# A change to a kernel

A Trainium2 kernel in raw Bass. Each change is traced through the code before it is run; then its result is given, and at the end why.

## The inputs

From the reference program:

~~~python
kernel_name = 'mk_xattn_ffn_d1_seqx_r4_c09d8c'
~~~

The reference program's inputs, by name, type and shape:

~~~text
x: float32 [8, 100, 256]
ctx_1024: float32 [8, 361, 256]
L0_ffn_ln1_g: float32 [256]
L0_ffn_ln1_b: float32 [256]
L0_ffn_attn_w: float32 [256, 256]
L0_ffn_ln2_g: float32 [256]
L0_ffn_ln2_b: float32 [256]
L0_ffn_gate_w: float32 [8, 256]
L0_ffn_gate_proj: float32 [8, 1024, 256]
L0_ffn_up_proj: float32 [8, 1024, 256]
L0_ffn_down_proj: float32 [8, 256, 1024]
~~~

## The kernel

This version passes the check below. Parts that the changes do not touch are left out, as marked.

~~~python
from contextlib import ExitStack
import concourse.bass as bass
from concourse import mybir
F32 = mybir.dt.float32
BF16 = mybir.dt.bfloat16
U32 = mybir.dt.uint32
I32 = mybir.dt.int32
ALU = mybir.AluOpType
ACT = mybir.ActivationFunctionType
AX_X = mybir.AxisListType.X
NB = 8
J = 100
NI = 361
H = 256
HC = H // 128
F = 1024
FC = F // 128
NE = 8
BR = 25
KB = 16
NK = -(-NI // BR)
CB = 4
CR = CB * BR
NC = -(-NI // CR)
ROWS = [min(CR, NI - c * CR) for c in range(NC)]
BLOCKS = [min(CB, NK - c * CB) for c in range(NC)]
# ... lines 27 to 32 stand in the diff
TOP = 2
# ... lines 34 to 41 stand in the diff
        def sb(name, shape, dt=F32):
            return stack.enter_context(nc.sbuf_tensor(name, shape, dt))
        def sem(name):
            return stack.enter_context(nc.semaphore(name))
# ... lines 46 to 52 stand in the diff
        shared = sb("shared", [128, W * (BR + 1) * 2])
        trail = sb("trail", [128, W, 2 * BR + 1], BF16)
        stage = sb("stage", [128, NC, NB, J])
        ctxn = sb("ctxn", [128, NC, NB, H])
        xs = sb("xs", [128, NB, H])
        xn = sb("xn", [128, NB, H])
        xT = sb("xT", [128, HC, NB, J])
        attn_w = sb("attn_w", [128, HC, H])
        gate_w = sb("gate_w", [128, HC, NE])
        ln_w = sb("ln_w", [128, 4, HC])
        ident = sb("ident", [128, 128])
# ... lines 64 to 73 stand in the diff
        step_in = sb("step_in", [128, 2, 2 * BR], BF16)
        top = sb("top", [128, NB, 8])
        logit = sb("logit", [128, NB, NE])
        topi = sb("topi", [128, NB, 8], U32)
        topf = sb("topf", [128, NB, 2])
        tops = sb("tops", [128, NB, 2])
# ... lines 80 to 82 left out
        before = sb("before", [128, ST], BF16)
# ... lines 84 to 89 left out
        ends = sb("ends", [128, NE])
        base = sb("base", [128, NE])
        place = sb("place", [128, NB, NE])
# ... lines 93 to 98 stand in the diff
        wrap = sb("wrap", [128, 2, NT])
# ... lines 100 to 107 stand in the diff
        row_in = flat[:, 2048:2560].rearrange("p (q h) -> p q h", q=2)
        flat = big[:, :, :].rearrange("p r w -> p (r w)")
# ... lines 110 to 116 stand in the diff
        xsq = cost[:, :, :].rearrange("p s r -> p (s r)")[:, BR + 1:BR + 1 + HC * NB * J].rearrange(
            "p (c b j) -> p c b j", c=HC, b=NB)
        bb = xn[0:CR, :, :].rearrange("p b h -> p (b h)")[:, 0:NB * J].rearrange("p (h n) -> p h n", h=2)
        half = shared[:, :].bitcast(BF16)
        NA = W * (BR + 1) * 2
# ... lines 122 to 130 stand in the diff
        s_cn = [sem(f"ctx_n_loaded{c}") for c in range(NC)]
        s_small = sem("small_loaded")
        s_w = [sem(f"expert_loaded{i}") for i in range(RING)]
        s_pool = sem("constants_ready")
        s_v = sem("vector_step")
        s_var = sem("variances_ready")
        s_std = sem("std_ready")
        s_norm = sem("normed_ready")
        s_tr = sem("transposed")
        s_trc = sem("transposed_copied")
# ... lines 141 to 146 left out
        s_skew = [sem(f"distances_skewed{c}") for c in range(NC)]
        s_rows = [sem(f"distance_rows_stored{c}") for c in range(NC)]
        s_prow = [sem(f"path_rows_stored{c}") for c in range(NC)]
        s_back = sem("path_steps")
        s_path = sem("path_copied")
# ... lines 152 to 162 stand in the diff
        s_sig = sem("gate_weights")
        s_gu = sem("gate_up_ready")
        s_silu = sem("silu_ready")
        s_hid = sem("hidden_ready")
        s_ht = sem("hidden_turned")
# ... lines 168 to 191 stand in the diff
        def _(sp):
            sp.dma_start(xs[0:J, :, :], x).then_inc(s_x, 16)
            for c in range(NC):
                n, o = ROWS[c], HC * NB * c * CR
                sp.dma_start(shared[:, o:o + HC * NB * n], ctx_t[:, o:o + HC * NB * n]).then_inc(s_ct[c], 16)
                sp.dma_start(ctxn[0:n, c, :, :], ctx_n[c * CR:c * CR + n, :, :]).then_inc(s_cn[c], 16)
            sp.dma_start(attn_w[:, :, :], attn_t).then_inc(s_small, 16)
            sp.dma_start(gate_w[:, :, :], gate_t).then_inc(s_small, 16)
            sp.dma_start(ln_w[:, :, :], ln).then_inc(s_small, 16)
            sp.wait_ge(s_pool, POOL_EARLY)
            for c in range(NC):
                sp.wait_ge(s_rows[c], 16)
# ... lines 204 to 207 left out
            def load_expert(e):
                r = weights[:, e % RING, :]
                n = HC * F
                sp.dma_start(r[:, 0:n], gate_proj[e]).then_inc(s_w[e % RING], 16)
                sp.dma_start(r[:, n:2 * n], up_proj[e]).then_inc(s_w[e % RING], 16)
# ... lines 213 to 236 stand in the diff
                sp.wait_ge(s_down, last_tile * 2 + 1)
                load_expert(e)
                sp.wait_ge(s_w[e % RING], 48 * (e // RING + 1))
                sp.sem_inc(s_ready, 1)
        @block.gpsimd
        def _(pool):
            pool.memset(ident[:, :], 0.0).then_inc(s_pool, 1)
            pool.memset(eps[:, :], EPS).then_inc(s_pool, 1)
            pool.wait_ge(s_pool, 2)
            pool.affine_select(out=ident[:, :], in_=ident[:, :], compare_op=ALU.not_equal, fill=1.0,
                               base=0, pattern=[[-1, 128]], channel_multiplier=1).then_inc(s_pool, 1)
            pool.memset(quarter[:, :], 0.25).then_inc(s_pool, 1)
            pool.memset(stage[:, NC - 1, :, :], 0.0).then_inc(s_pool, 1)
            pool.memset(big[:, :, :], BIG).then_inc(s_pool, 1)
            pool.memset(cost[:, 0, :], BIG).then_inc(s_pool, 1)
            pool.iota(iota_e[:, :], pattern=[[1, NE]], base=0, channel_multiplier=0,
                      allow_small_or_imprecise_dtypes=True).then_inc(s_pool, 1)
            pool.iota(steps[:, :], pattern=[[ST, MT]], base=0, channel_multiplier=0,
                      allow_small_or_imprecise_dtypes=True).then_inc(s_pool, 1)
            pool.iota(tile_no[:, :], pattern=[[1, NT]], base=0, channel_multiplier=0,
                      allow_small_or_imprecise_dtypes=True).then_inc(s_pool, 1)
# ... lines 258 to 300 stand in the diff
                    nc.scalar.activation(xT[:, c, G * h:G * h + G, :],
                                         bank[2 * c + h][:, 0:G * J].rearrange("p (b j) -> p b j", b=G),
                                         ACT.Copy, scale=-2.0).then_inc(s_trc, 1)
            def row_norms(c):
                act.wait_ge(s_cn[c], 16)
                for b in range(NB):
                    if c + b:
                        act.wait_ge(s_aa, c * NB + b)
                    nc.scalar.activation(sq[0:ROWS[c], :], ctxn[0:ROWS[c], c, b, :], ACT.Square,
                                         accum_out=aa[0:ROWS[c], c, b:b + 1]).then_inc(s_aa, 1)
            row_norms(0)
            for c in range(NC):
                if c + 1 < NC:
                    row_norms(c + 1)
                for h in range(2):
                    act.wait_ge(s_sqd, 2 * c + h + 1)
                    v = stage[0:ROWS[c], c, G * h:G * h + G, :]
                    nc.scalar.activation(v, v, ACT.Sqrt).then_inc(s_dist, 1)
                act.wait_ge(s_dist, 2 * c + 2)
                if c == NC - 1:
                    act.wait_ge(s_pool, POOL_EARLY)
                nr = BLOCKS[c] * BR
                act.dma_start(rows_out[c * CR:c * CR + nr, :, :], stage[0:nr, c, :, :]).then_inc(s_rows[c], 16)
            for s0, s1 in COPIES:
                act.wait_ge(s_back, W - s0)
# ... lines 326 to 352 stand in the diff
                act.wait_ge(s_gu, n + 1)
                if not isinstance(n, int) or n >= 2:
                    act.wait_ge(s_hid, n - 1)
                nc.scalar.activation(act_g[:, q, :], bank[q][:, :], ACT.Silu).then_inc(s_silu, 1)
            def copy_hidden(n, q):
                act.wait_ge(s_ht, n + 1)
                if not isinstance(n, int) or n >= 2:
# ... lines 360 to 378 stand in the diff
                tile(2 * i + 1, 1)
                tile(2 * i + 2, 0)
            silu(2 * NT - 1, 1)
# ... lines 382 to 384 left out
        def _(dve):
            done = [0]
            def link(ins):
# ... lines 388 to 408 stand in the diff
                    dve.wait_ge(s_trc, HC * h + c + 1)
                    v = xT[:, c, G * h:G * h + G, :]
                    nc.vector.tensor_tensor(xsq[:, c, G * h:G * h + G, :], v, v, ALU.mult).then_inc(s_xsq, 1)
            dve.wait_ge(s_pool, POOL_EARLY)
# ... lines 413 to 427 left out
            dve.wait_ge(s_pool, POOL_EARLY)
# ... lines 429 to 434 left out
            for s in range(W):
                if s % CB == 0 and s // CB < NC:
                    dve.wait_ge(s_skew[s // CB], 16 * BLOCKS[s // CB])
                nc.vector.stream_shuffle(cost[:, s + 1, 0:1], cost[:, s, BR:BR + 1],
                                         [(p & 16) | ((p - 1) & 15) for p in range(32)]).then_inc(s_v, 1)
                nc.vector.tensor_tensor(best[:, s % 2, :], cost[:, s, 0:BR], cost[:, s, 1:BR + 1], ALU.min).then_inc(s_v, 1)
# ... lines 441 to 444 left out
            dve.wait_ge(s_pool, POOL_ALL)
# ... lines 446 to 461 left out
            for s in reversed(range(W)):
                if s < W - 1:
                    nc.vector.stream_shuffle(trail[:, s, 0:1], trail[:, s + 1, 2 * BR:2 * BR + 1], down).then_inc(s_v, 1)
                    t = trail[:, s + 1, 0:2]
                    pair = bass.AP(tensor=t.tensor, offset=t.offset, ap=[list(t.ap[0]), [2, BR], [2, 2]])
                    nc.vector.tensor_tensor(step0.rearrange("p (r t) -> p r t", t=2), pair,
                                            goes[:, s + 1, 0:BR, :], ALU.mult).then_inc(s_v, 1)
                    done[0] += 2
                    dve.wait_ge(s_v, done[0])
                nc.vector.tensor_tensor_scan(trail[:, s, 1:2 * BR + 1],
# ... lines 472 to 510 stand in the diff
            link(last)
            for b in range(NB):
                nc.vector.max_index(out=topi[0:J, b, :], in_max=top[0:J, b, :], in_values=logit[0:J, b, :])
            nc.vector.tensor_tensor(tops[0:J, :, 0], top[0:J, :, 0], top[0:J, :, 1], ALU.subtract)
            nc.vector.tensor_tensor(tops[0:J, :, 1], top[0:J, :, 1], top[0:J, :, 0], ALU.subtract).then_inc(s_dif, 1)
            dve.wait_ge(s_dif, 1)
            link(nc.vector.tensor_copy(topf[0:J, :, :], topi[0:J, :, 0:2]))
            for k in range(TOP):
                last = nc.vector.tensor_tensor(picked[0:J, k, :, :], iota_e[0:J, :].unsqueeze(1).to_broadcast([J, NB, NE]),
                                               topf[0:J, :, k:k + 1].to_broadcast([J, NB, NE]), ALU.is_equal)
# ... lines 521 to 530 stand in the diff
                                         steps[:, :].unsqueeze(1).to_broadcast([128, NE, MT]), ALU.is_gt))
            link(nc.vector.tensor_reduce(tiles[:, :], more[:, :, :], AX_X, ALU.add))
            link(nc.vector.tensor_tensor_scan(ends[:, :], tiles[:, :], zero8[:, :], 0.0, ALU.add, ALU.add))
            link(nc.vector.tensor_tensor(base[:, :], ends[:, :], tiles[:, :], ALU.subtract))
            link(nc.vector.tensor_scalar(base[:, :], base[:, :], float(ST), None, ALU.mult))
            link(nc.vector.tensor_tensor(place[0:J, :, :], bank[7][0:J, 0:NB * NE].rearrange("p (b e) -> p b e", b=NB),
                                         base[0:J, :].unsqueeze(1).to_broadcast([J, NB, NE]), ALU.add))
            for k in range(TOP):
# ... lines 539 to 545 stand in the diff
            link(nc.vector.tensor_scalar(tile_e[:, :], tile_e[:, :], float(NE - 1), None, ALU.min))
            nc.vector.tensor_scalar(wrap[:, 0, :], tile_e[:, :], float(RING), -float(RING), ALU.is_ge, ALU.mult)
            link(nc.vector.tensor_scalar(wrap[:, 1, :], tile_e[:, :], float(2 * RING), -float(RING), ALU.is_ge, ALU.mult))
            link(nc.vector.tensor_tensor(wrap[:, 0, :], wrap[:, 0, :], wrap[:, 1, :], ALU.add))
            link(nc.vector.tensor_tensor(tile_w[:, :], wrap[:, 0, :], tile_e[:, :], ALU.add))
# ... lines 551 to 556 stand in the diff
                    dve.wait_ge(s_gu, 2 * t - 2)
                for c in range(HC):
# ... lines 559 to 561 left out
            def hidden(n, q):
# ... lines 563 to 565 left out
                nc.vector.tensor_tensor(hid[:, q, :], act_g[:, q, :], bank[2 + q][:, :], ALU.mult).then_inc(s_hid, 1)
            def scale(t, p):
# ... lines 568 to 574 stand in the diff
            hidden(0, 0)
# ... lines 576 to 585 stand in the diff
                scale(t - 1, 1 - p)
                hidden(2 * t + 2, 0)
# ... lines 588 to 596 left out
        def _(pe):
            pe.wait_ge(s_pool, POOL_FIRST)
            for h in range(2):
                for c in range(HC):
# ... lines 601 to 604 left out
                    last.then_inc(s_tr, 1)
            for n in range(2 * NC):
# ... lines 607 to 609 left out
                pe.wait_ge(s_trc, HC * h + HC)
# ... lines 611 to 618 left out
                if c == 0:
                    pe.wait_ge(s_xsq, HC * h + HC)
                    for kc in range(HC):
                        last = nc.tensor.matmul(bank[h][0:CR, 0:G * J], quarter[:, :],
                                                xsq[:, kc, G * h:G * h + G, :].rearrange("p b j -> p (b j)"),
                                                start=(kc == 0), stop=(kc == HC - 1))
                    last.then_inc(s_bb, 1)
# ... lines 626 to 663 stand in the diff
            for d in range(1, NB):
                nc.tensor.matmul(bank[7][0:J, d * NE:NB * NE], ones[0:J, 0:J], chosen_f[:, 0:(NB - d) * NE],
                                 start=False, stop=(d == NB - 1))
            for b in range(NB):
# ... lines 668 to 681 stand in the diff
                    last = nc.tensor.transpose(bank[7][:, c * ST:(c + 1) * ST],
                                               row_in[:, p, c * 128:(c + 1) * 128],
                                               ident[:, :])
                last.then_inc(s_in_t, 1)
# ... lines 686 to 707 left out
            def down(n, q, t, p, at):
# ... lines 709 to 711 left out
                for f in range(4):
                    o = 2 * HC * F + (4 * q + f) * H
# ... lines 714 to 724 stand in the diff
                if not isinstance(t, int) or t < NT - 1:
# ... lines 726 to 738 stand in the diff
    import numpy as np
    import concourse.bacc as bacc
# ... lines 741 to 761 left out
        args.append(nc.dram_tensor(name, a.shape, mybir.dt.from_np(a.dtype), kind="ExternalInput").ap())
    args.append(nc.dram_tensor("out", (NB * J + ST, H), F32, kind="ExternalOutput").ap())
    align_and_route(nc, *args)
    got = run_bass_kernel_spmd(nc, [arrays], core_ids=[0]).results[0]["out"]
    return np.ascontiguousarray(got[0:NB * J].reshape(NB, J, H))
~~~

## The check

Each version is built for the chip and then run in the instruction-level simulator with its race detector on. The run must end, and the outputs must be finite and agree with the reference within bounds. A version can fail by a data race, a semaphore race, a deadlock, NaN or inf, wrong values, a read of memory that it has not written, or a refusal by the build. The simulator fills memory that was never written with NaN and refuses most reads of bytes that still belong to an earlier tile. The race detector takes semaphore waits and drains, with what follows from them, as order. Queue order serves between TensorE's matmuls and transposes, except in the row-tile case below; on another engine it does not order a compute instruction's write after an earlier compute instruction's read, whatever the distance. It also counts as data races, when nothing orders them, two engines on one PSUM bank and 32-partition quadrant, reads included; two matmuls from different row tiles of one tiling mode into one bank and quadrant; and two Pool instructions in which different Q7 cores both read or both write the same 16 partitions, the cores being counted from each operand's start partition. A wait on an engine's compute instruction covers its earlier compute instructions. Most reads of SBUF or PSUM bytes last written under another tensor's name are refused, padding included.

## Change 1, to the kernel above

~~~diff
--- before.py
+++ after.py
@@ -27,6 +27,8 @@
 W = J + NK - 1
 END_K, END_R = (NI - 1) // BR, (NI - 1) % BR
 G = 4
+PG = NB // 2
+LAG = [0, 1, 2, 3, 4]
 BIG = 1e30
 EPS = 1e-5
 RING = 3
@@ -34,8 +36,6 @@
 ST = 128
 NT = (TOP * NB * J + NE * (ST - 1)) // ST
 MT = -(-NB * J // ST)
-ROW = H + 4
-ID, W2, WD, E1 = H, H + 1, H + 2, H + 3
 EW = 3 * HC * F
 def align_and_route(nc, x, ctx_t, ctx_n, ln, attn_t, gate_t, gate_proj, up_proj, down_proj, out):
     with ExitStack() as stack:
@@ -46,7 +46,7 @@
         bank = [stack.enter_context(nc.psum_tensor(f"bank{i}", [128, 512], F32)) for i in range(8)]
         rows_out = nc.dram_tensor("distance_rows", (NK * BR, NB, J), F32, kind="Internal").ap()
         rows_back = nc.dram_tensor("path_rows", (NK * BR, NB, J), F32, kind="Internal").ap()
-        routed = nc.dram_tensor("routed_rows", (NT * ST, ROW), F32, kind="Internal").ap()
+        normed = nc.dram_tensor("normed_rows", (NB * J, H), F32, kind="Internal").ap()
         weights = sb("weights", [128, RING, EW])
         big = sb("big", [128, BR, W])
         cost = sb("cost", [128, W + 1, BR + 1])
@@ -64,10 +64,11 @@
         quarter = sb("quarter", [128, CR])
         seed = sb("seed", [128, 2 * BR], BF16)
         first = sb("first", [128, 2])
-        bn6 = sb("bn6", [128, NB, 6])
-        mv = sb("mv", [128, NB, 2])
-        std = sb("std", [128, NB])
-        rstd = sb("rstd", [128, NB])
+        bn6 = sb("bn6", [128, 3, NB, 6])
+        mv = sb("mv", [128, 3, NB, 2])
+        std = sb("std", [128, 3, NB])
+        rstd = sb("rstd", [128, 3, NB])
+        shift = sb("shift", [128, 3, NB])
         aa = sb("aa", [128, NC, NB])
         eps = sb("eps", [128, 1])
         best = sb("best", [128, 2, BR])
@@ -93,6 +94,8 @@
         hit = sb("hit", [128, TOP, NB, NE])
         placef = sb("placef", [128, TOP, NB])
         slot = sb("slot", [128, TOP, NB], U32)
+        inner = sb("inner", [128, TOP, NB])
+        outer = sb("outer", [128, TOP, NB])
         tile_no = sb("tile_no", [128, NT])
         passed = sb("passed", [128, NT, NE])
         tile_e = sb("tile_e", [128, NT])
@@ -100,8 +103,15 @@
         tile_w = sb("tile_w", [128, NT])
         table = sb("table", [1, 2, NT], I32)
         ends_i = sb("ends_i", [1, NE], I32)
-        blank = sb("blank", [128, ROW])
+        row_no = sb("row_no", [128, ST])
+        tile_first = sb("tile_first", [128, NT])
+        token_1 = sb("token_1", [128, TOP, NB])
+        behind = sb("behind", [128, 1])
         slot_w = sb("slot_w", [128, NT])
+        slot_t = sb("slot_t", [128, NT])
+        empty = sb("empty", [128, NT])
+        fetch = sb("fetch", [128, NT], U32)
+        target = sb("target", [128, NT], U32)
         flat = cost[:, :, :].rearrange("p s r -> p (s r)")
         act_g = flat[:, 0:1024].rearrange("p (q f) -> p q f", q=2)
         hid = flat[:, 1024:2048].rearrange("p (q f) -> p q f", q=2)
@@ -110,7 +120,6 @@
         hidT = flat[:, 0:1024].rearrange("p (q f s) -> p q f s", q=2, f=4)
         tT = flat[:, 1024:1536].rearrange("p (q c s) -> p q c s", q=2, c=HC)
         scaled = flat[:, 1536:2048].rearrange("p (q h) -> p q h", q=2)
-        token = sb("token", [128, 2], U32)
         ctxT = [shared[:, HC * NB * c * CR:HC * NB * (c * CR + ROWS[c])].rearrange("p (k b r) -> p k b r", k=HC, b=NB)
                 for c in range(NC)]
         sq = cost[:, :, :].rearrange("p s r -> p (s r)")[:, 2048:2048 + H]
@@ -122,9 +131,11 @@
         ups = half[:, 0:NA].rearrange("p (s r t) -> p s r t", s=W, t=2)
         goes = half[:, NA:2 * NA].rearrange("p (s r t) -> p s r t", s=W, t=2)
         spare = ctxn[:, :, :, :].rearrange("p c b h -> p (c b h)")
-        zs = spare[:, 0:NB * ROW].rearrange("p (b h) -> p b h", b=NB)
-        hs = spare[:, NB * ROW:NB * (ROW + H)].rearrange("p (b h) -> p b h", b=NB)
-        rows = shared[:, 0:NT * ROW].rearrange("p (t h) -> p t h", t=NT)
+        zs = spare[:, 0:NB * H].rearrange("p (b h) -> p b h", b=NB)
+        hs = spare[:, NB * H:2 * NB * H].rearrange("p (b h) -> p b h", b=NB)
+        n = TOP * NB
+        match = shared[:, 0:n * ST].rearrange("p (n s) -> p n s", n=n)
+        marks = shared[:, n * ST:n * (ST + 2 * NT)].rearrange("p (n k t) -> p n k t", n=n, k=2)
         wflat = weights[:, :, :].rearrange("p r n -> p (r n)")
         s_x = sem("x_loaded")
         s_ct = [sem(f"ctx_t_loaded{c}") for c in range(NC)]
@@ -152,11 +163,18 @@
         s_unskew = [sem(f"path_staged{c}") for c in range(NC)]
         s_exp = sem("expanded")
         s_x2 = sem("residual_added")
+        s_mv = [sem(f"variances{n}") for n in range(3)]
+        s_dev = [sem(f"deviations{n}") for n in range(3)]
+        s_scale = [None, sem("scales1"), sem("scales2")]
         s_y = sem("second_norm")
         s_z = sem("third_norm")
+        s_zt = sem("third_norm_turned")
+        s_ztc = sem("third_norm_copied")
         s_att = sem("attn_ready")
         s_h = sem("h_ready")
         s_t = sem("t_ready")
+        s_tt = sem("t_turned")
+        s_ttc = sem("t_copied")
         s_log = sem("logits_ready")
         s_sum = sem("x_plus_h_ready")
         s_dif = sem("gate_difference")
@@ -168,24 +186,23 @@
         s_htc = sem("hidden_copied")
         s_down = sem("down_ready")
         s_o = sem("tile_scaled")
-        s_rin = sem("tile_rows_copied")
         s_in = sem("tile_inputs_ready")
         s_in_t = sem("tile_inputs_turned")
         s_ready = sem("experts_ready")
-        s_blank = sem("routed_rows_cleared")
         s_rank = sem("ranks_ready")
         s_pick = sem("choices_for_ranks")
-        s_slot = sem("slots_ready")
+        s_match = sem("slots_matched")
+        s_marks = sem("slots_filled")
+        s_index = sem("slot_tokens_ready")
+        s_saved = sem("normed_rows_stored")
         s_table = sem("tables_ready")
-        s_scat = sem("rows_routed")
-        s_load = [sem(f"routed_rows_loaded{i}") for i in range(NT // 4)]
-        s_tiles = sem("tiles_on_chip")
+        s_row = [sem(f"tile_rows_loaded{p}") for p in range(2)]
         s_init = sem("output_started")
         s_added = sem("tile_added")
         block = stack.enter_context(nc.Block())
         POOL_FIRST = 4
         POOL_EARLY = 7
-        POOL_ALL = POOL_EARLY + 12
+        POOL_ALL = POOL_EARLY + 15
         COPIES = [(76, W), (44, 76), (12, 44), (8, 12), (4, 8), (0, 4)]
         D_BANK = [4, 5, 6, 7, 2, 3]
         @block.sync
@@ -213,24 +230,25 @@
                 sp.dma_start(r[:, 2 * n:3 * n], down_proj[e]).then_inc(s_w[e % RING], 16)
             for e in range(RING):
                 load_expert(e)
+            def stage_path(c):
+                sp.wait_ge(s_prow[c], 16 * BLOCKS[c])
+                nr = BLOCKS[c] * BR
+                sp.dma_start(stage[0:nr, c, :, :], rows_back[c * CR:c * CR + nr, :, :]).then_inc(s_unskew[c], 16)
             for n, c in enumerate(reversed(range(NC))):
                 sp.wait_ge(s_path, len(COPIES) - NC + 1 + n)
                 for k in range(c * CB, c * CB + BLOCKS[c]):
                     sp.dma_start(rows_back[k * BR:(k + 1) * BR, :, :].rearrange("r b j -> b r j"),
                                  big[k:128:KB, :, k:k + J]).then_inc(s_prow[c], 16)
+                if c < NC - 1:
+                    stage_path(c + 1)
+            stage_path(0)
             for e in range(RING):
                 sp.wait_ge(s_w[e], 48)
                 sp.sem_inc(s_ready, 1)
-            sp.wait_ge(s_sum, 1)
+            sp.wait_ge(s_t, PG)
+            sp.dma_start(normed.rearrange("(b j) h -> j b h", b=NB), zs[0:J, :, :]).then_inc(s_saved, 16)
+            sp.wait_ge(s_sum, PG)
             sp.dma_start(out[0:NB * J, :].rearrange("(b j) h -> j b h", b=NB), xs[0:J, :, :]).then_inc(s_init, 16)
-            sp.wait_ge(s_scat, 16 * TOP * NB)
-            for i in range(NT // 4):
-                sp.dma_start(rows[:, 4 * i:4 * i + 4, :],
-                             routed[4 * i * ST:4 * (i + 1) * ST, :].rearrange("(t p) h -> p t h", p=ST)
-                             ).then_inc(s_load[i], 16)
-            for i in range(NT // 4):
-                sp.wait_ge(s_load[i], 16)
-                sp.sem_inc(s_tiles, 4)
             sp.wait_ge(s_table, 1)
             for e in range(RING, NE):
                 last_tile = sp.value_load(ends_i[0:1, e - RING:e - RING + 1], min_val=0, max_val=NT)
@@ -258,43 +276,51 @@
             pool.memset(zero8[:, :], 0.0).then_inc(s_pool, 1)
             pool.memset(ones[:, :], 1.0).then_inc(s_pool, 1)
             pool.memset(before[:, :], 1.0).then_inc(s_pool, 1)
-            pool.memset(blank[:, :], 0.0).then_inc(s_pool, 1)
-            pool.wait_ge(s_pool, POOL_EARLY + 7)
+            pool.iota(row_no[:, :], pattern=[[1, ST]], base=0, channel_multiplier=0,
+                      allow_small_or_imprecise_dtypes=True).then_inc(s_pool, 1)
+            pool.iota(tile_first[:, :], pattern=[[ST, NT]], base=0, channel_multiplier=0,
+                      allow_small_or_imprecise_dtypes=True).then_inc(s_pool, 1)
+            for k in range(TOP):
+                pool.iota(token_1[:, k, :], pattern=[[J, NB]], base=1, channel_multiplier=1,
+                          allow_small_or_imprecise_dtypes=True).then_inc(s_pool, 1)
+            pool.iota(behind[:, :], pattern=[[0, 1]], base=NB * J + 1, channel_multiplier=1,
+                      allow_small_or_imprecise_dtypes=True).then_inc(s_pool, 1)
+            pool.wait_ge(s_pool, POOL_EARLY + 11)
             pool.affine_select(out=before[:, :], in_=before[:, :], compare_op=ALU.is_gt, fill=0.0,
                                base=0, pattern=[[1, ST]], channel_multiplier=-1).then_inc(s_pool, 1)
-            pool.iota(blank[:, ID:ID + 1], pattern=[[0, 1]], base=NB * J, channel_multiplier=1,
-                      allow_small_or_imprecise_dtypes=True).then_inc(s_pool, 1)
-            pool.wait_ge(s_pool, POOL_EARLY + 9)
-            for t in range(NT):
-                pool.dma_start(routed[t * ST:(t + 1) * ST, :], blank[:, :]).then_inc(s_blank, 16)
             pool.wait_ge(s_dot, 2 * NC)
             pool.memset(ups[:, :, :, 1], 1.0).then_inc(s_pool, 1)
             pool.memset(ups[:, W - 1, 0, 0:1], 0.0).then_inc(s_pool, 1)
             pool.memset(goes[:, W - 1, 0, 0:1], 0.0).then_inc(s_pool, 1)
-            pool.wait_ge(s_exp, NB)
-            pool.iota(zs[:, :, ID], pattern=[[J, NB]], base=0, channel_multiplier=1,
-                      allow_small_or_imprecise_dtypes=True).then_inc(s_pool, 1)
-            pool.wait_ge(s_pool, POOL_ALL + 1)
-            pool.wait_ge(s_blank, 16 * NT)
-            pool.wait_ge(s_slot, 1)
-            for b in range(NB):
-                for k in range(TOP):
-                    pool.indirect_dma_start(routed[:, :], bass.IndirectOffsetOnAxis(ap=slot[0:J, k, b:b + 1], axis=0),
-                                            zs[0:J, b, :], None).then_inc(s_scat, 16)
+            for g in range(PG):
+                pool.wait_ge(s_h, g + 1)
+                pool.tensor_tensor(xs[0:J, 2 * g:2 * g + 2, :], xs[0:J, 2 * g:2 * g + 2, :],
+                                   hs[0:J, 2 * g:2 * g + 2, :], ALU.add).then_inc(s_sum, 1)
+            def fetch_rows(t):
+                if t >= 2:
+                    pool.wait_ge(s_in_t, t - 1)
+                pool.indirect_dma_start(row_in[:, t % 2, :], None, normed[:, :],
+                                        bass.IndirectOffsetOnAxis(ap=fetch[:, t:t + 1], axis=0)
+                                        ).then_inc(s_row[t % 2], 16)
+            pool.wait_ge(s_saved, 16)
+            pool.wait_ge(s_index, 1)
+            fetch_rows(0)
+            fetch_rows(1)
             pool.wait_ge(s_init, 16)
             for t in range(NT):
-                p = t % 2
+                if t + 2 < NT:
+                    fetch_rows(t + 2)
                 pool.wait_ge(s_o, t + 1)
                 if t:
                     pool.wait_ge(s_added, 16 * t)
-                pool.indirect_dma_start(out[:, :], bass.IndirectOffsetOnAxis(ap=token[:, p:p + 1], axis=0),
-                                        scaled[:, p, :], None, compute_op=ALU.add).then_inc(s_added, 16)
+                pool.indirect_dma_start(out[:, :], bass.IndirectOffsetOnAxis(ap=target[:, t:t + 1], axis=0),
+                                        scaled[:, t % 2, :], None, compute_op=ALU.add).then_inc(s_added, 16)
             pool.wait_ge(s_added, 16 * NT)
         @block.scalar
         def _(act):
             act.wait_ge(s_var, 1)
             act.wait_ge(s_pool, POOL_FIRST)
-            nc.scalar.activation(std[0:J, :], mv[0:J, :, 1], ACT.Sqrt, bias=eps[0:J, :]).then_inc(s_std, 1)
+            nc.scalar.activation(std[0:J, 0, :], mv[0:J, 0, :, 1], ACT.Sqrt, bias=eps[0:J, :]).then_inc(s_std, 1)
             for h in range(2):
                 for c in range(HC):
                     act.wait_ge(s_tr, HC * h + c + 1)
@@ -326,27 +352,46 @@
                 nc.scalar.activation(big[:, :, s0:s1].rearrange("p r w -> p w r"),
                                      trail[:, s0:s1, 2:2 * BR + 1:2][:, :, ::-1],
                                      ACT.Copy).then_inc(s_path, 1)
-            for c in reversed(range(NC)):
-                nr = BLOCKS[c] * BR
-                act.wait_ge(s_prow[c], 16 * BLOCKS[c])
-                act.dma_start(stage[0:nr, c, :, :], rows_back[c * CR:c * CR + nr, :, :]).then_inc(s_unskew[c], 16)
-            for n in range(3):
-                for g in range(2):
-                    act.wait_ge(s_var, 2 + 2 * n + g)
-                    nc.scalar.activation(std[0:J, G * g:G * g + G], mv[0:J, G * g:G * g + G, 1],
-                                         ACT.Sqrt, bias=eps[0:J, :]).then_inc(s_std, 1)
-                if n == 1:
-                    act.wait_ge(s_small, 48)
-                if n >= 1:
-                    for b in range(NB):
-                        act.wait_ge(s_tr, 4 + (n - 1) * NB + b + 1)
-                        if n == 2:
-                            act.wait_ge(s_att, NB)
-                        for c in range(HC):
-                            last = nc.scalar.activation(xT[:, c, b, :], bank[2 + b % 2][:, c * J:(c + 1) * J],
-                                                        ACT.Identity, scale=ln_w[:, 2 * n - 2, c:c + 1],
-                                                        bias=ln_w[:, 2 * n - 1, c:c + 1])
-                        last.then_inc(s_trc, 1)
+            def deviation(n, g):
+                act.wait_ge(s_mv[n], g + 1)
+                nc.scalar.activation(std[0:J, n, 2 * g:2 * g + 2], mv[0:J, n, 2 * g:2 * g + 2, 1],
+                                     ACT.Sqrt, bias=eps[0:J, :]).then_inc(s_dev[n], 1)
+            def norm(n, g, src, ready):
+                act.wait_ge(s_scale[n], g + 1)
+                for b in (2 * g, 2 * g + 1):
+                    last = nc.scalar.activation(zs[0:J, b, :], src[0:J, b, :], ACT.Identity,
+                                                scale=rstd[0:J, n, b:b + 1], bias=shift[0:J, n, b:b + 1])
+                last.then_inc(ready, 1)
+            def copy_turned(g, first_bank, gain, turned, copied):
+                act.wait_ge(turned, g + 1)
+                for c in range(HC):
+                    last = nc.scalar.activation(xT[:, c, 2 * g:2 * g + 2, :],
+                                                bank[first_bank + g % 2][:, 2 * c * J:2 * (c + 1) * J].rearrange(
+                                                    "p (b j) -> p b j", b=2),
+                                                ACT.Identity, scale=ln_w[:, gain, c:c + 1],
+                                                bias=ln_w[:, gain + 1, c:c + 1])
+                last.then_inc(copied, 1)
+            act.wait_ge(s_small, 48)
+            for turn in range(1, PG + 4):
+                g1, g2, g3 = turn - 1, turn - 2, turn - 4
+                if g1 < PG:
+                    deviation(0, g1)
+                if 0 <= g2 < PG:
+                    deviation(1, g2)
+                if 0 <= g3 < PG:
+                    deviation(2, g3)
+                if 0 <= g2 < PG:
+                    if g2 == 0:
+                        act.wait_ge(s_exp, PG)
+                    norm(1, g2, xn, s_z)
+                if 0 <= g3 < PG:
+                    act.wait_ge(s_zt, g3 + 1)
+                    norm(2, g3, hs, s_t)
+                if 0 <= g2 < PG:
+                    copy_turned(g2, 0, 0, s_zt, s_ztc)
+                if 0 <= g3 < PG:
+                    act.wait_ge(s_att, g3 + 1)
+                    copy_turned(g3, 2, 2, s_tt, s_ttc)
             act.wait_ge(s_dif, 1)
             nc.scalar.activation(tops[0:J, :, :], tops[0:J, :, :], ACT.Sigmoid).then_inc(s_sig, 1)
             def silu(n, q):
@@ -360,19 +405,11 @@
                     act.wait_ge(s_down, n)
                 nc.scalar.activation(hidT[:, q, :, :], bank[4 + q][:, :].rearrange("p (f j) -> p f j", f=4),
                                      ACT.Copy).then_inc(s_htc, 1)
-            def row_copy(t, p):
-                act.wait_ge(s_tiles, t + 1)
-                if not isinstance(t, int) or t >= 2:
-                    act.wait_ge(s_in_t, t - 1)
-                nc.scalar.activation(row_in[:, p, :], rows[:, bass.ds(t, 1), 0:H].rearrange("p a h -> p (a h)"),
-                                     ACT.Copy).then_inc(s_rin, 1)
             def tile(t, p):
-                row_copy(t + 1, 1 - p)
                 silu(2 * t + 1, 1)
                 copy_hidden(2 * t, 0)
                 silu(2 * t + 2, 0)
                 copy_hidden(2 * t + 1, 1)
-            row_copy(0, 0)
             silu(0, 0)
             tile(0, 0)
             with act.Fori(0, (NT - 2) // 2) as i:
@@ -388,21 +425,18 @@
                 done[0] += 1
                 ins.then_inc(s_v, 1)
                 dve.wait_ge(s_v, done[0])
-            def stats(g0, g1):
-                for b in range(g0, g1):
-                    last = nc.vector.bn_stats(out=bn6[0:J, b, :], in_=xs_of[b])
-                link(last)
-                for b in range(g0, g1):
-                    last = nc.vector.bn_aggr(out=mv[0:J, b, :], in_=bn6[0:J, b, :])
-                last.then_inc(s_var, 1)
             dve.wait_ge(s_x, 16)
-            xs_of = [xs[0:J, b, :] for b in range(NB)]
-            stats(0, NB)
+            for b in range(NB):
+                last = nc.vector.bn_stats(out=bn6[0:J, 0, b, :], in_=xs[0:J, b, :])
+            link(last)
+            for b in range(NB):
+                last = nc.vector.bn_aggr(out=mv[0:J, 0, b, :], in_=bn6[0:J, 0, b, :])
+            last.then_inc(s_var, 1)
             dve.wait_ge(s_std, 1)
             dve.wait_ge(s_var, 1)
-            link(nc.vector.reciprocal(rstd[0:J, :], std[0:J, :]))
+            link(nc.vector.reciprocal(rstd[0:J, 0, :], std[0:J, 0, :]))
             for b in range(NB):
-                nc.vector.tensor_scalar(xn[0:J, b, :], xs[0:J, b, :], mv[0:J, b, 0:1], rstd[0:J, b:b + 1],
+                nc.vector.tensor_scalar(xn[0:J, b, :], xs[0:J, b, :], mv[0:J, 0, b, 0:1], rstd[0:J, 0, b:b + 1],
                                         ALU.subtract, ALU.mult).then_inc(s_norm, 1)
             for h in range(2):
                 for c in range(HC):
@@ -472,39 +506,56 @@
                                              ups[:, s, 0:BR, :].rearrange("p r t -> p (r t)"), step0,
                                              trail[:, s, 0:1], ALU.mult, ALU.add).then_inc(s_back, 1)
                 dve.wait_ge(s_back, W - s)
-            for b in range(NB):
-                dve.wait_ge(s_exp, b + 1)
-                nc.vector.tensor_tensor(xs[0:J, b, :], xs[0:J, b, :], bank[b][0:J, 0:H], ALU.add).then_inc(s_x2, 1)
-            srcs = [xs, xn, xn]
-            for n in range(3):
-                if n == 2:
-                    for b in range(NB):
-                        dve.wait_ge(s_att, b + 1)
-                        dve.wait_ge(s_y, b + 1)
-                        nc.vector.tensor_tensor(hs[0:J, b, :], xn[0:J, b, :], bank[4 + b % 2][0:J, 0:H],
-                                                ALU.add).then_inc(s_h, 1)
-                src = [xs, xn, hs][n]
-                dst = [xn, zs, zs][n]
-                up = [s_y, s_z, s_t][n]
-                got = [s_x2, s_y, s_h][n]
-                xs_of = [src[0:J, b, :] for b in range(NB)]
-                dve.wait_ge(got, NB)
-                if n:
-                    dve.wait_ge([None, s_y, s_z][n], NB)
-                for g in range(2):
-                    stats(G * g, G * g + G)
-                    dve.wait_ge(s_std, 2 + 2 * n + g)
-                    dve.wait_ge(s_var, 2 + 2 * n + g)
-                    link(nc.vector.reciprocal(rstd[0:J, G * g:G * g + G], std[0:J, G * g:G * g + G]))
-                    for b in range(G * g, G * g + G):
-                        if n == 2:
-                            dve.wait_ge(s_tr, 4 + b + 1)
-                        nc.vector.tensor_scalar(dst[0:J, b, 0:H], src[0:J, b, :], mv[0:J, b, 0:1], rstd[0:J, b:b + 1],
-                                                ALU.subtract, ALU.mult).then_inc(up, 1)
-            for b in range(NB):
-                last = nc.vector.tensor_tensor(xs[0:J, b, :], xs[0:J, b, :], hs[0:J, b, :], ALU.add)
-            last.then_inc(s_sum, 1)
-            dve.wait_ge(s_log, NB)
+            def two(a, g):
+                return a[0:J, 2 * g:2 * g + 2, :]
+            def pair(i):
+                return bank[i][0:J, :].rearrange("p (b h) -> p b h", b=2)
+            for turn in range(PG + 4):
+                g0, g1, g2, g3, g4 = (turn - n for n in LAG)
+                if g0 < PG:
+                    dve.wait_ge(s_exp, g0 + 1)
+                    nc.vector.tensor_tensor(two(xs, g0), two(xs, g0), pair(4 + g0), ALU.add).then_inc(s_x2, 1)
+                for n, g in ((0, g1), (1, g2), (2, g4)):
+                    if 0 <= g < PG:
+                        dve.wait_ge(s_dev[n], g + 1)
+                        last = nc.vector.reciprocal(rstd[0:J, n, 2 * g:2 * g + 2], std[0:J, n, 2 * g:2 * g + 2])
+                if turn:
+                    link(last)
+                for n, g in ((1, g2), (2, g4)):
+                    if 0 <= g < PG:
+                        dve.wait_ge(s_mv[n], g + 1)
+                        nc.vector.scalar_tensor_tensor(shift[0:J, n, 2 * g:2 * g + 2], mv[0:J, n, 2 * g:2 * g + 2, 0], -1.0,
+                                                       rstd[0:J, n, 2 * g:2 * g + 2], ALU.mult, ALU.mult
+                                                       ).then_inc(s_scale[n], 1)
+                if 0 <= g1 < PG:
+                    dve.wait_ge(s_mv[0], g1 + 1)
+                    for b in (2 * g1, 2 * g1 + 1):
+                        nc.vector.tensor_scalar(xn[0:J, b, :], xs[0:J, b, :], mv[0:J, 0, b, 0:1], rstd[0:J, 0, b:b + 1],
+                                                ALU.subtract, ALU.mult).then_inc(s_y, 1)
+                if g0 < PG:
+                    dve.wait_ge(s_x2, g0 + 1)
+                    for b in (2 * g0, 2 * g0 + 1):
+                        last = nc.vector.bn_stats(out=bn6[0:J, 0, b, :], in_=xs[0:J, b, :])
+                if 0 <= g3 < PG:
+                    dve.wait_ge(s_att, g3 + 1)
+                    dve.wait_ge(s_exp, PG)
+                    nc.vector.tensor_tensor(two(hs, g3), two(xn, g3), pair(4 + g3 % 2), ALU.add).then_inc(s_h, 1)
+                if 0 <= g1 < PG:
+                    dve.wait_ge(s_y, 2 * g1 + 2)
+                    for b in (2 * g1, 2 * g1 + 1):
+                        last = nc.vector.bn_stats(out=bn6[0:J, 1, b, :], in_=xn[0:J, b, :])
+                if 0 <= g3 < PG:
+                    dve.wait_ge(s_h, g3 + 1)
+                    for b in (2 * g3, 2 * g3 + 1):
+                        last = nc.vector.bn_stats(out=bn6[0:J, 2, b, :], in_=hs[0:J, b, :])
+                if turn < PG + 3:
+                    link(last)
+                for n, g in ((0, g0), (1, g1), (2, g3)):
+                    if 0 <= g < PG:
+                        for b in (2 * g, 2 * g + 1):
+                            last = nc.vector.bn_aggr(out=mv[0:J, n, b, :], in_=bn6[0:J, n, b, :])
+                        last.then_inc(s_mv[n], 1)
+            dve.wait_ge(s_log, PG)
             link(nc.vector.tensor_copy(logit[0:J, :, :], bank[6][0:J, 0:NB * NE].rearrange("p (b e) -> p b e", b=NB)))
             for b in range(NB):
                 last = nc.vector.max(out=top[0:J, b, :], in_=logit[0:J, b, :])
@@ -521,10 +572,6 @@
             link(last)
             nc.vector.tensor_tensor(chosen[0:J, :, :], picked[0:J, 0, :, :], picked[0:J, 1, :, :],
                                     ALU.add).then_inc(s_pick, 1)
-            nc.vector.tensor_copy(zs[0:J, :, E1], topf[0:J, :, 0])
-            dve.wait_ge(s_sig, 1)
-            nc.vector.tensor_copy(zs[0:J, :, W2], tops[0:J, :, 1])
-            nc.vector.tensor_tensor(zs[0:J, :, WD], tops[0:J, :, 0], tops[0:J, :, 1], ALU.subtract)
             dve.wait_ge(s_rank, 1)
             link(nc.vector.tensor_copy(count[:, :], bank[7][:, NB * NE:NB * NE + NE]))
             link(nc.vector.tensor_tensor(more[:, :, :], count[:, :].unsqueeze(2).to_broadcast([128, NE, MT]),
@@ -539,7 +586,27 @@
                 last = nc.vector.tensor_tensor(hit[0:J, k, :, :], picked[0:J, k, :, :], place[0:J, :, :], ALU.mult)
             link(last)
             link(nc.vector.tensor_reduce(placef[0:J, :, :], hit[0:J, :, :, :], AX_X, ALU.add))
-            nc.vector.tensor_copy(slot[0:J, :, :], placef[0:J, :, :]).then_inc(s_slot, 1)
+            link(nc.vector.tensor_copy(slot[0:J, :, :], placef[0:J, :, :]))
+            link(nc.vector.tensor_scalar(slot[0:J, :, :], slot[0:J, :, :], ST - 1, None, ALU.bitwise_and))
+            link(nc.vector.tensor_copy(inner[0:J, :, :], slot[0:J, :, :]))
+            link(nc.vector.tensor_tensor(outer[0:J, :, :], placef[0:J, :, :], inner[0:J, :, :], ALU.subtract))
+            n = TOP * NB
+            outer_b = outer[0:J, :, :].rearrange("p k b -> p (k b)").unsqueeze(2).to_broadcast([J, n, NT])
+            link(nc.vector.tensor_tensor(marks[0:J, :, 1, :], outer_b,
+                                         tile_first[0:J, :].unsqueeze(1).to_broadcast([J, n, NT]), ALU.is_equal))
+            nc.vector.tensor_tensor(marks[0:J, :, 0, :], marks[0:J, :, 1, :],
+                                    token_1[0:J, :, :].rearrange("p k b -> p (k b)").unsqueeze(2).to_broadcast([J, n, NT]),
+                                    ALU.mult)
+            dve.wait_ge(s_sig, 1)
+            for k in range(TOP):
+                o = slice(k * NB, (k + 1) * NB)
+                nc.vector.tensor_tensor(marks[0:J, o, 1, :], marks[0:J, o, 1, :],
+                                        tops[0:J, :, k:k + 1].to_broadcast([J, NB, NT]), ALU.mult)
+            for q in range(0, n, 4):
+                nc.vector.tensor_tensor(match[0:J, q:q + 4, :],
+                                        inner[0:J, :, :].rearrange("p k b -> p (k b)")[:, q:q + 4].unsqueeze(2).to_broadcast([J, 4, ST]),
+                                        row_no[0:J, :].unsqueeze(1).to_broadcast([J, 4, ST]),
+                                        ALU.is_equal).then_inc(s_match, 1)
             link(nc.vector.tensor_tensor(passed[:, :, :], ends[:, :].unsqueeze(1).to_broadcast([128, NT, NE]),
                                          tile_no[:, :].unsqueeze(2).to_broadcast([128, NT, NE]), ALU.is_le))
             link(nc.vector.tensor_reduce(tile_e[:, :], passed[:, :, :], AX_X, ALU.add))
@@ -551,6 +618,13 @@
             nc.vector.tensor_scalar(table[:, 1, :], tile_w[0:1, :], float(EW), None, ALU.mult)
             nc.vector.tensor_copy(table[:, 0, :], tile_e[0:1, :])
             nc.vector.tensor_copy(ends_i[:, :], ends[0:1, :]).then_inc(s_table, 1)
+            dve.wait_ge(s_marks, 1)
+            nc.vector.tensor_copy(slot_t[:, :], bank[0][:, 0:NT])
+            link(nc.vector.tensor_copy(slot_w[:, :], bank[0][:, NT:2 * NT]))
+            nc.vector.tensor_scalar(fetch[:, :], slot_t[:, :], 1.0, 0.0, ALU.subtract, ALU.max)
+            link(nc.vector.tensor_scalar(empty[:, :], slot_t[:, :], 0.0, behind[:, :], ALU.is_equal, ALU.mult))
+            nc.vector.scalar_tensor_tensor(target[:, :], empty[:, :], 1.0, slot_t[:, :],
+                                           ALU.subtract, ALU.add).then_inc(s_index, 1)
             def inputs(t, p):
                 dve.wait_ge(s_in_t, t + 1)
                 if not isinstance(t, int) or t >= 2:
@@ -568,7 +642,6 @@
                 dve.wait_ge(s_down, 2 * t + 3)
                 if not isinstance(t, int) or t >= 2:
                     dve.wait_ge(s_added, 16 * (t - 1))
-                nc.vector.tensor_copy(token[:, p:p + 1], rows[:, bass.ds(t, 1), ID])
                 nc.vector.tensor_scalar(scaled[:, p, :], bank[6][:, 0:H], slot_w[:, bass.ds(t, 1)], None,
                                         ALU.mult).then_inc(s_o, 1)
             inputs(0, 0)
@@ -576,10 +649,6 @@
             inputs(1, 1)
             hidden(1, 1)
             hidden(2, 0)
-            dve.wait_ge(s_tiles, NT)
-            link(nc.vector.tensor_tensor(slot_w[:, :], rows[:, :, E1], tile_e[:, :], ALU.is_equal))
-            link(nc.vector.tensor_tensor(slot_w[:, :], rows[:, :, WD], slot_w[:, :], ALU.mult))
-            link(nc.vector.tensor_tensor(slot_w[:, :], rows[:, :, W2], slot_w[:, :], ALU.add))
             def tile(t, p):
                 inputs(t + 1, 1 - p)
                 hidden(2 * t + 1, 1)
@@ -626,38 +695,46 @@
             for c in reversed(range(NC)):
                 pe.wait_ge(s_unskew[c], 16)
                 for b in range(NB):
-                    last = nc.tensor.matmul(bank[b][0:J, 0:H], stage[0:ROWS[c], c, b, :], ctxn[0:ROWS[c], c, b, :],
-                                            start=(c == NC - 1), stop=(c == 0))
-                    if c == 0:
+                    last = nc.tensor.matmul(bank[4 + b // 2][0:J, b % 2 * H:(b % 2 + 1) * H], stage[0:ROWS[c], c, b, :], ctxn[0:ROWS[c], c, b, :],
+                                            start=(c == NC - 1 and b % 2 == 0), stop=(c == 0 and b % 2 == 1))
+                    if c == 0 and b % 2:
                         last.then_inc(s_exp, 1)
-            def turn(n, src_sem):
-                for b in range(NB):
-                    pe.wait_ge(src_sem, b + 1)
-                    if b >= 2:
-                        pe.wait_ge(s_trc, 4 + n * NB + b - 1)
-                    elif n == 0:
-                        pe.wait_ge(s_x2, NB)
-                    for c in range(HC):
-                        last = nc.tensor.transpose(bank[2 + b % 2][:, c * J:(c + 1) * J],
-                                                   zs[0:J, b, c * 128:(c + 1) * 128], ident[0:J, 0:J])
-                    last.then_inc(s_tr, 1)
-            turn(0, s_z)
+            def turn_pair(g, first_bank, ready, turned, copied):
+                pe.wait_ge(ready, g + 1)
+                if g >= 2:
+                    pe.wait_ge(copied, g - 1)
+                for c in range(HC):
+                    for b in range(2):
+                        o = (2 * c + b) * J
+                        last = nc.tensor.transpose(bank[first_bank + g % 2][:, o:o + J],
+                                                   zs[0:J, 2 * g + b, c * 128:(c + 1) * 128], ident[0:J, 0:J])
+                last.then_inc(turned, 1)
             pe.wait_ge(s_small, 48)
-            for b in range(NB):
-                pe.wait_ge(s_trc, 4 + b + 1)
-                if b >= 2:
-                    pe.wait_ge(s_h, b - 1)
-                for c in range(HC):
-                    last = nc.tensor.matmul(bank[4 + b % 2][0:J, 0:H], xT[:, c, b, :], attn_w[:, c, :],
-                                            start=(c == 0), stop=(c == HC - 1))
-                last.then_inc(s_att, 1)
-            turn(1, s_t)
-            for b in range(NB):
-                pe.wait_ge(s_trc, 4 + NB + b + 1)
-                for c in range(HC):
-                    last = nc.tensor.matmul(bank[6][0:J, b * NE:(b + 1) * NE], xT[:, c, b, :], gate_w[:, c, :],
-                                            start=(c == 0), stop=(c == HC - 1))
-                last.then_inc(s_log, 1)
+            for turn in range(2, PG + 4):
+                g2, g3 = turn - 2, turn - 4
+                if g2 < PG:
+                    turn_pair(g2, 0, s_z, s_zt, s_ztc)
+                if 0 <= g3:
+                    turn_pair(g3, 2, s_t, s_tt, s_ttc)
+                if g2 < PG:
+                    pe.wait_ge(s_ztc, g2 + 1)
+                    pe.wait_ge(s_x2, min(g2 + 1, 2))
+                    if g2 >= 2:
+                        pe.wait_ge(s_h, g2 - 1)
+                    for b in range(2):
+                        for c in range(HC):
+                            last = nc.tensor.matmul(bank[4 + g2 % 2][0:J, b * H:(b + 1) * H], xT[:, c, 2 * g2 + b, :],
+                                                    attn_w[:, c, :], start=(c == 0), stop=(c == HC - 1))
+                    last.then_inc(s_att, 1)
+                if 0 <= g3:
+                    pe.wait_ge(s_ttc, g3 + 1)
+                    if g3 == 0:
+                        pe.wait_ge(s_x2, PG)
+                    for b in (2 * g3, 2 * g3 + 1):
+                        for c in range(HC):
+                            last = nc.tensor.matmul(bank[6][0:J, b * NE:(b + 1) * NE], xT[:, c, b, :], gate_w[:, c, :],
+                                                    start=(c == 0), stop=(c == HC - 1))
+                    last.then_inc(s_log, 1)
             pe.wait_ge(s_pick, 1)
             chosen_f = chosen[0:J, :, :].rearrange("p b e -> p (b e)")
             nc.tensor.matmul(bank[7][0:J, 0:NB * NE], before[0:J, 0:J], chosen_f, start=True, stop=False)
@@ -668,14 +745,22 @@
                 last = nc.tensor.matmul(bank[7][:, NB * NE:NB * NE + NE], ones[0:J, :], chosen_f[:, b * NE:(b + 1) * NE],
                                         start=(b == 0), stop=(b == NB - 1))
             last.then_inc(s_rank, 1)
+            n = TOP * NB
+            for i in range(n):
+                pe.wait_ge(s_match, i // 4 + 1)
+                last = nc.tensor.matmul(bank[0][:, 0:2 * NT], match[0:J, i, :],
+                                        marks[0:J, i, :, :].rearrange("p k t -> p (k t)"),
+                                        start=(i == 0), stop=(i == n - 1))
+            last.then_inc(s_marks, 1)
+            pe.wait_ge(s_index, 1)
             pe.wait_ge(s_table, 1)
             pe.sem_inc(s_down, 1)
             def expert(t):
                 return pe.value_load(table[0:1, 0, bass.ds(t, 1)], min_val=0, max_val=NE - 1)
             def place_of(t):
                 return pe.value_load(table[0:1, 1, bass.ds(t, 1)], min_val=0, max_val=(RING - 1) * EW)
-            def turn_in(t, p):
-                pe.wait_ge(s_rin, t + 1)
+            def turn_in(t, p, loads):
+                pe.wait_ge(s_row[p], 16 * loads)
                 if not isinstance(t, int) or t >= 1:
                     pe.wait_ge(s_in, t)
                 for c in range(HC):
@@ -714,11 +799,11 @@
                     last = nc.tensor.matmul(bank[6][:, 0:H], hidT[:, q, f, :],
                                             wflat[:, bass.ds(at + o, H)], start=(q == 0 and f == 0), stop=(q == 1 and f == 3))
                 last.then_inc(s_down, 1)
-            def tile(t, p):
+            def tile(t, p, loads):
                 here = place_of(t)
                 gate_up(2 * t + 1, 1, p, here)
                 if not isinstance(t, int) or t < NT - 1:
-                    turn_in(t + 1, 1 - p)
+                    turn_in(t + 1, 1 - p, loads)
                 turn_hidden(2 * t, 0)
                 if not isinstance(t, int) or t:
                     down(2 * t - 1, 1, t - 1, 1 - p, place_of(t - 1))
@@ -726,13 +811,13 @@
                     first_half(t + 1, 1 - p)
                 turn_hidden(2 * t + 1, 1)
                 down(2 * t, 0, t, p, here)
-            turn_in(0, 0)
+            turn_in(0, 0, 1)
             first_half(0, 0)
-            tile(0, 0)
+            tile(0, 0, 1)
             with pe.Fori(0, (NT - 2) // 2) as i:
-                tile(2 * i + 1, 1)
-                tile(2 * i + 2, 0)
-            tile(NT - 1, 1)
+                tile(2 * i + 1, 1, i + 2)
+                tile(2 * i + 2, 0, i + 2)
+            tile(NT - 1, 1, 0)
             down(2 * NT - 1, 1, NT - 1, 1, place_of(NT - 1))
 def kernel(x, ctx_1024, L0_ffn_ln1_g, L0_ffn_ln1_b, L0_ffn_attn_w, L0_ffn_ln2_g, L0_ffn_ln2_b,
            L0_ffn_gate_w, L0_ffn_gate_proj, L0_ffn_up_proj, L0_ffn_down_proj):
~~~

### Trace

1. Diff, in order.
- Constants: PG = 4 and LAG added, ROW and its columns removed.
- DRAM: `routed` becomes `normed` (800 × 256).
- SBUF: bn6/mv/std/rstd gain a leading 3; `shift`, `inner`, `outer`, `row_no`, `tile_first`, `token_1`, `behind`, `slot_t`, `empty`, `fetch`, `target` are added; `blank` and `token` go.
- Views: zs and hs resized in ctxn; `match` and `marks` laid in `shared`.
- Semaphores replaced; POOL_ALL is +15.
- SP: path staging moves here, plus the `normed` store.
- Pool: new iotas, xs += hs, gathers into row_in, scatters by `target`.
- ACT, DVE, PE: the norms become a lagged pipeline over pairs.
- DVE and PE: slot tables are built by matmul into bank 0; `turn_in` takes a load count.

2. Do sizes and constants agree? NK = 15, W = 114, NT = 2616 // 128 = 20. `shared` has 114·26·2 = 5928 floats; match takes 2048 and marks 16·40 = 640, so it ends at 2688. zs and hs take 4096 of ctxn's 8192. Pool increments after 7: three iotas, zero8, ones, before make 6; row_no, tile_first, two token_1 and behind make 11; `wait_ge(s_pool, POOL_EARLY + 11)` fits. The affine_select makes 12 and three memsets 15, matching POOL_ALL.

3. Path staging on SP. Does `stage_path(c)` overwrite stage while its old rows are still being stored? SP already passed `sp.wait_ge(s_rows[c], 16)` for every c. The trips run write 3, write 2, stage 3, write 1, stage 2, write 0, stage 1, stage 0. Each staging waits for `16 * BLOCKS[c]`, so the DRAM rows have landed.

4. Expansion in banks 4 to 7. Two groups share a bank: `start=(c == NC - 1 and b % 2 == 0)`. The Trainium skill's PSUM page says a first matmul clears the bits over the whole bank in its quadrants, and a later one without the flag overwrites where the bit is clear. For c = 3, b = 0 clears and writes columns 0:256; b = 1 finds clear bits and overwrites 256:512; c = 2, 1, 0 add. s_exp reaches 4, which is PG.

5. Does the pipeline hang? At turn T, DVE needs s_dev for pairs T-1, T-2, T-4; ACT issues those first in its turn T from DVE's turn T-1. ACT's norms then use DVE's s_scale of turn T. PE's two `turn_pair` calls follow s_z and s_t, both signalled before ACT waits in `copy_turned`. DVE's hs at turn T wants s_att for pair T-3, from PE's turn T-1. First trip (T = 1): only deviation(0,0). Middle (T = 4): pairs 3, 2, 0. Last (T = 7): pair 3 of the third norm. `link(last)` has a reciprocal at turns 1 to 7 and a bn_stats at turns 0 to 6. No cycle appears.

6. Reused memory in the pipeline. Bank 4 for pair 2: PE waits `s_h` ≥ 1 after DVE read pair 0. Banks 4 and 5 at first use: s_x2 ≥ 1 and 2. Bank 6: s_x2 ≥ 4. zs pair g is overwritten by norm 2 only after `s_zt` g+1; xT pair g only after `s_att` g+1. zs in ctxn waits for `s_exp` PG, as does hs. Pool's xs update follows s_h, which covers DVE's earlier reads of xs. These close.

7. Slot arithmetic. slot is placef as U32, masked by 127; outer is placef − inner, a multiple of 128, compared with tile_first = 128·t. The immediate `ST - 1` is an integer; the Trainium skill's scalar-operand page says raw-bit mode takes it as a raw pattern, so 127 masks as intended if encoded so. Each of these steps is wrapped in `link`, which waits for completion.

8. Marks. The order on DVE is:
`link(... marks[0:J, :, 1, :] ... is_equal)`, then `nc.vector.tensor_tensor(marks[0:J, :, 0, :], marks[0:J, :, 1, :], ...)`, then `dve.wait_ge(s_sig, 1)`, then for k the write `nc.vector.tensor_tensor(marks[0:J, o, 1, :], marks[0:J, o, 1, :], ...)`.
The first multiply reads plane 1 for all n = 16; the k = 0 instruction writes plane 1 for n = 0..7 and k = 1 for n = 8..15. Is the write held behind that read? The multiply carries neither `link` nor `then_inc`. The only wait between is on s_sig, raised by ACT's Sigmoid after `s_dif`. DVE raised s_dif before `topf`, well ahead of the multiply, so s_sig says nothing about it. The hunk prints these lines consecutively, leaving no hidden wait.

9. Does queue order serve instead? The stated check gives that only to TensorE; on DVE it does not order a write after an earlier read at any distance. The bytes overlap: partitions 0:100, plane 1, 20 columns per n. The neighbouring code takes care elsewhere: every in-place update of base, slot and tops has a wait before it. Here the read-then-write pair has none, so an unordered pair remains on every schedule.

10. Remaining places. The bank-0 matmuls wait for s_match, which covers marks, and follow ACT's reading of bank 0 through s_log and later DVE work. Empty slots give fetch = max(−1, 0) = 0 and target = NB·J + 1 + p − 1, inside 928 rows. Gathers: tile t+2 waits `s_in_t` ≥ t+1; PE's counts are 1 for tiles 0 and 1, then i+2 for tiles 2i+2 and 2i+3, so i = 0 gives the second load per parity and i = 8 the tenth. These agree.

11. Weighing: layout, counts, pipeline order and gathers trace clean. The unordered write of `marks` plane 1 after the plane-0 multiply's read is certain on any schedule and is met before outputs could differ. The forecast is a data race on VectorE.

Verdict before the run: it fails with a data race (chance of passing: 8 in 100).

### Result

The version failed with a data race.

~~~text
RaceCondition: Single-core race (core 0)
WRITE(shared) without proper synchronization with prior op READ(shared) which is DVE instruction #890, but this WRITE is only synchronized with DVE instructions through #889.
Prior Instruction I-2200 : DVE TensorTensor wait:S[vector_step]>=621 out=[dt.float32@shared_set+2048:[[5928, 100], [40, 16], [1, 20]]] in=[dt.float32@shared_set+2068:[[5928, 100], [40, 16], [1, 20]], dt.float32@token_1_set:[[16, 100], [1, 16], [0, 20]]] op=AluOpType.mult 
Current Instruction I-2202 : DVE TensorTensor wait:S[gate_weights]>=1 out=[dt.float32@shared_set+2068:[[5928, 100], [40, 8], [1, 20]]] in=[dt.float32@shared_set+2068:[[5928, 100], [40, 8], [1, 20]], dt.float32@tops_set:[[16, 100], [2, 8], [0, 20]]] op=AluOpType.mult 
~~~

## Trying a fix

Step 8 found this fault. I-2200 is the plane-0 multiply, reading plane 1 at offset 2068; I-2202 is the k = 0 update, ordered only through #889 because `gate_weights` does not cover #890. A completion wait on the multiply must precede both k updates.

~~~diff
--- before.py
+++ after.py
@@ -595,7 +595,7 @@
             link(nc.vector.tensor_tensor(marks[0:J, :, 1, :], outer_b,
                                          tile_first[0:J, :].unsqueeze(1).to_broadcast([J, n, NT]), ALU.is_equal))
-            nc.vector.tensor_tensor(marks[0:J, :, 0, :], marks[0:J, :, 1, :],
-                                    token_1[0:J, :, :].rearrange("p k b -> p (k b)").unsqueeze(2).to_broadcast([J, n, NT]),
-                                    ALU.mult)
+            link(nc.vector.tensor_tensor(marks[0:J, :, 0, :], marks[0:J, :, 1, :],
+                                         token_1[0:J, :, :].rearrange("p k b -> p (k b)").unsqueeze(2).to_broadcast([J, n, NT]),
+                                         ALU.mult))
             dve.wait_ge(s_sig, 1)
             for k in range(TOP):
~~~

`link` raises `s_v` on the multiply and waits for it, so both k updates follow its read. The count stays in step through `done`, no memory is added, and the wait depends on nothing later, so no cycle arises. The remaining risk is a second fault in code the run had not reached: the bank-0 sums, the U32 conversions or the gathers. Their waits and counts trace clean, so a pass is likely. Chance of passing: 85 in 100.

The patched version passed the check.

The pass confirms that the missing wait was the fault and that nothing later in the check fails; the patched version was not run on a chip. The patch cures the fault with one completion wait, which covers the k = 0 and k = 1 updates alike. The wait on `s_v` could also stand after `dve.wait_ge(s_sig, 1)`, still ahead of the k loop.

## Why change 1 failed

The rule is the stated check's: outside TensorE, queue order does not order a compute instruction's write after an earlier compute instruction's read. Before the change no buffer was rewritten here: the weights went from `tops` to their own columns of `zs`, W2 and WD.

Harm on a chip is unclear: the Trainium skill's VectorE page says the next op does not start until the pipe empties, but also that an op which is not held starts earlier, and it measures stale reads after writes, not this write after a read.

The trace in hindsight. Steps 8 and 9 decided it: they found the exact pair, and saw that `s_sig` orders nothing here. Step 9's "every in-place update of base, slot and tops has a wait before it" is true: base and slot are updated in place after a `link`, and tops only by ACT's Sigmoid, after its wait on `s_dif`. Step 10's "PE's counts are 1 for tiles 0 and 1, then i+2" agrees with `turn_in(0, 0, 1)` and `tile(0, 0, 1)`. The pass of the patched version settles for the simulator the doubts of steps 3 to 7 and 10, since the repair leaves those lines alone. That includes step 7's mask, which was left conditional ("if encoded so"). Step 1's "zs and hs resized in ctxn" is wrong for `hs`: only `zs` shrinks, from `NB * ROW` to `NB * H`, while `hs` keeps its size and moves.

To carry over. When an instruction on an engine other than TensorE writes bytes, in place or not, check that every earlier reader of those bytes, on the same engine too, is covered by a wait or a drain; a wait on another engine's semaphore counts only if that increment is ordered after the read.
